# A change to a kernel

A Trainium2 kernel in raw Bass. Each change is traced through the code before it is run; then its result is given, and at the end why.

## The inputs

From the reference program:

~~~python
kernel_name = 'mk_seq_postln_d1_jaxref_r8_5db0ee'
~~~

The reference program's inputs, by name, type and shape:

~~~text
L0_attn_x: float32 [1, 2048, 128]
L0_attn_Wd_q_w: float32 [128, 64]
L0_attn_Wd_q_b: float32 [64]
L0_attn_Wu_q_w: float32 [64, 128]
L0_attn_Wu_q_b: float32 [128]
L0_attn_Wq_r_w: float32 [64, 128]
L0_attn_Wq_r_b: float32 [128]
L0_attn_Wk_r_w: float32 [128, 128]
L0_attn_Wk_r_b: float32 [128]
L0_attn_Wd_kv_w: float32 [128, 64]
L0_attn_Wd_kv_b: float32 [64]
L0_attn_Wu_k_w: float32 [64, 128]
L0_attn_Wu_k_b: float32 [128]
L0_attn_Wu_v_w: float32 [64, 128]
L0_attn_Wu_v_b: float32 [128]
L0_attn_Wo_w: float32 [128, 128]
L0_attn_Wo_b: float32 [128]
L0_ffn_weight: float32 [128, 128]
L0_ffn_bias: float32 [128]
~~~

## The kernel

This version passes the check below. Parts that the changes do not touch are left out, as marked.

~~~python
from contextlib import ExitStack
import numpy as np
import concourse.bass as bass
from concourse import mybir
ALU = mybir.AluOpType
ACT = mybir.ActivationFunctionType
AX = mybir.AxisListType
F32 = mybir.dt.float32
BF16 = mybir.dt.bfloat16
U32 = mybir.dt.uint32
I32 = mybir.dt.int32
P = 128
S = 2048
D = 128
H = 16
HD = D // H
DL = 64
QC = 512
NC = S // QC
QT = QC // P
KC = S // QC
HQ = 4
QROWS = HQ * HD
NQ = H // HQ
KB = S // P
NPART = 3
KROWS = NPART * NPART * HD
MROWS = NPART
VW = 32
STEPS = NQ * KB
LEAD = 4
FILLS = STEPS * HQ
PAIRS = FILLS // 2
BLK = 32
NB = D // BLK
FP6_MAX = 7.5
EPS_Q = 1e-30
EPS_LN = 1e-5
INV_TEMP = 1.0 / float(np.sqrt(H + DL + DL))
E0, R0, PVB, MISC = 0, 2, 6, 7
FIRST_PAIRS = 2 * (KB + LEAD)
ROUNDS = [("q", 0)] + [("k", n) for n in range(NC)] + [("q", n) for n in range(1, NC)]
DVE_ROUNDS = 1 + NC
ROPE_BANKS = ((E0, E0 + 1, PVB), (R0, R0 + 1, R0 + 2))
LAT_BANKS = (R0 + 3, MISC)
MISC_STEP = {"out0": 1, "oT": 4, "wo": 7, "max0": 12, "out1": 17, "max1": 28, "out2": 33, "xT": 39, "ffn": 42,
             "max2": 44, "out3": 49, "max3": 60}
MISC_USE = {name: n for n, name in enumerate(MISC_STEP)}
MISC_FIRST = 2
MISC_N = len(MISC_STEP)
FREE = FILLS - HQ * (KB + LEAD)
START = 2
QUANT_AT = (15, 16, 17, 19, 20, 22, 23, 25, 28, 29, 31, 32, 35)
QUANT_STEPS = len(QUANT_AT)
NEWTON = 12
RSQRT_MAGIC = float(0x5F3759DF)
NORM_GAP = 3
CHAIN_STEPS = NQ + 4 + 4 + 2 + (QUANT_STEPS - 1) + 4 + 4 + 2
TAIL_USE = {"out0": 0, "oT": 1, "wo": 2, "xT": 3, "ffn": 4}
def misc_before(c, name):
    if isinstance(c, int) and c == NC:
        return MISC_FIRST + MISC_N * NC - 1 + TAIL_USE[name]
    return MISC_FIRST + MISC_N * c + MISC_USE[name]
def tiles(ap):
    return ap.rearrange("p (t d) -> p t d", t=QT)
def spread(col, n):
    return col.unsqueeze(2).to_broadcast([P, n, BLK])
class Chain:
    def __init__(self, eng, semaphore, first=0):
        self.eng, self.sem, self.base, self.k = eng, semaphore, first, 0
    def did(self, ins):
        ins.then_inc(self.sem, 1)
        self.k += 1
    def need(self):
        self.eng.wait_ge(self.sem, self.base + self.k)
def build(nc, xT, x_rows, w_down, w_latent, w_kr, bias_cols, wv_bias, wo, wo_bias, w_ffn, ffn_bias,
          cosT, sinT, ones_rows, ident_in, out):
    nc.disable_value_cache = True
    q_parts = nc.dram_tensor("q_parts", (NC * NPART, P, QC), BF16, kind="Internal").ap()
    k_parts = nc.dram_tensor("k_parts", (NC * NPART, P, QC), BF16, kind="Internal").ap()
    with ExitStack() as ctx:
        def sb(name, shape, dt):
            return ctx.enter_context(nc.sbuf_tensor(name, shape, dt))
        def sem(name):
            return ctx.enter_context(nc.semaphore(name))
        KS = sb("KS", [P, NQ, NC, HQ, QC], BF16)
        QS = sb("QS", [P, NQ, HQ, QC], BF16)
        VS = sb("VS", [P, KB, H, VW], F32)
        probs = sb("probs", [P, 2, HQ, QC], F32)
        xT_sb = sb("xT_sb", [P, S], F32)
        lat = sb("lat", [P, S], F32)
        wd_sb = sb("wd_sb", [P, P], F32)
        wl_sb = sb("wl_sb", [P, 3, P], F32)
        wkr_sb = sb("wkr_sb", [P, 2, P], F32)
        bc_sb = sb("bc_sb", [P, 7], F32)
        bv_sb = sb("bv_sb", [1, P], F32)
        ones_row = sb("ones_row", [1, P], F32)
        wo_sb = sb("wo_sb", [P, P], F32)
        brow_sb = sb("brow_sb", [P, 2, P], F32)
        wf_sb = sb("wf_sb", [P, P], F32)
        wfT = sb("wfT", [P, P], F32)
        ident = sb("ident", [P, P], F32)
        identb = sb("identb", [P, P], BF16)
        work = sb("work", [P, 11, QC], F32)
        kq_bf = sb("kq_bf", [P, 2, NPART, QC], BF16)
# ... lines 106 to 122 left out
        blkinv = sb("blkinv", [P, QT * NB], F32)
        cos_sb = probs[:, 0, :, :].rearrange("p a b -> p (a b)")
        sin_sb = probs[:, 1, :, :].rearrange("p a b -> p (a b)")
        outT, o_rows, oT2, xres, r1, x1, qt_buf, qe_buf, qr_buf, xd, y = [work[:, i, :] for i in range(11)]
        xdT = oT2
        ps = ctx.enter_context(nc.psum_tensor("ps", [P, 8, QC], F32))
        down_loaded = sem("down_loaded")
        w_loaded = sem("w_loaded")
        x_loaded = [sem(f"x_loaded{i}") for i in range(NC)]
        table_loaded = [sem(f"table_loaded{i}") for i in range(NC)]
        wf_loaded = sem("wf_loaded")
        late_loaded = sem("late_loaded")
        consts_set = sem("consts_set")
        identb_set = sem("identb_set")
        lat_full = sem("lat_full")
        lat_ready = sem("lat_ready")
        proj_full = sem("proj_full")
        proj_used = sem("proj_used")
        rope_step = sem("rope_step")
        rope_in = sem("rope_in")
# ... lines 143 to 145 left out
        rest1 = sem("rest1")
        part2 = sem("part2")
        part3 = sem("part3")
        stored = sem("stored")
        v_full = sem("v_full")
        v_ready = sem("v_ready")
        wq_ready = sem("wq_ready")
        ones_loaded = sem("ones_loaded")
        k0_loaded = [sem(f"k0_loaded{i}") for i in range(NC)]
        k_loaded = [sem(f"k_loaded{i}") for i in range(NQ)]
        q_loaded = [sem(f"q_loaded{i}") for i in range(NQ)]
        max_loaded = [sem(f"max_loaded{i}") for i in range(NQ)]
        e_full = sem("e_full")
# ... lines 159 to 165 left out
        misc_full = sem("misc_full")
        misc_used = sem("misc_used")
# ... lines 168 to 175 left out
        y_stored = sem("y_stored")
        def bank(i):
            return ps[:, i, :]
        def exp_ring(c, n):
            free = n - FREE
            if isinstance(c, int) and free >= 2:
                return E0 + free % (PVB - E0), PVB - E0
            return E0 + n % 2, 2
        def first_pair(p):
            if p < 2 * KB:
                kc, a = divmod(p, KB // 2)
                return (2 * a, kc), (2 * a + 1, kc)
            mstep, half = divmod(p - 2 * KB, 2)
            return (mstep, 2 * half), (mstep, 2 * half + 1)
        misc_bf = ps[:, MISC, :].bitcast(BF16)[:, 0:P]
        sums = ps[:, MISC, :].rearrange("p (t i w) -> p t i w", t=QT, i=HQ)
        with nc.Block() as block:
            @block.sync
            def _(sp):
                def load_table(s):
                    cols = slice(s * QC, (s + 1) * QC)
                    for table, src in ((cos_sb, cosT), (sin_sb, sinT)):
                        sp.dma_start(table[:, cols], src[:, cols]).then_inc(table_loaded[s], 16)
                def load_x(s):
                    cols = slice(s * QC, (s + 1) * QC)
                    sp.dma_start(xT_sb[:, cols], xT[:, cols]).then_inc(x_loaded[s], 16)
                for dst, src in ((wd_sb[:], w_down), (bc_sb[:], bias_cols)):
                    sp.dma_start(dst, src).then_inc(down_loaded, 16)
                load_x(0)
                for dst, src in ((wl_sb[:], w_latent), (wkr_sb[:], w_kr)):
                    sp.dma_start(dst, src).then_inc(w_loaded, 16)
                load_table(0)
                sp.dma_start(wf_sb[:], w_ffn).then_inc(wf_loaded, 16)
                for s in range(1, NC):
                    load_x(s)
                    load_table(s)
                for dst, src in ((bv_sb[:], wv_bias), (ident[:], ident_in), (wo_sb[:], wo),
                                 (brow_sb[:, 0, :], wo_bias.partition_broadcast(P)),
                                 (brow_sb[:, 1, :], ffn_bias.partition_broadcast(P))):
                    sp.dma_start(dst, src).then_inc(late_loaded, 16)
                sp.dma_start(KS[KROWS:KROWS + MROWS].rearrange("p n c h s -> p (n c h) s"),
                             ones_rows.unsqueeze(1).to_broadcast([MROWS, H * NC, QC])).then_inc(ones_loaded, 16)
                def load_q(chunk, quad):
                    src = q_parts[bass.ds(chunk * NPART, NPART), quad * QROWS:(quad + 1) * QROWS, :]
                    for i in range(NPART):
                        rows = slice(i * NPART * HD, (i + 1) * NPART * HD)
                        sp.dma_start(QS[rows, quad, :, :].rearrange("p h s -> p (h s)"),
                                     src.rearrange("j (d h) s -> j d (h s)", h=HQ)).then_inc(q_loaded[quad], 16)
                def load_k(quad, s, signal):
                    for i in range(NPART):
                        rows = slice(i * NPART * HD, (i + 1) * NPART * HD)
                        src = k_parts[s * NPART + i, quad * QROWS:(quad + 1) * QROWS, :]
                        src = src.rearrange("(d h) s -> d (h s)", h=HQ).unsqueeze(0)
                        sp.dma_start(KS[rows, quad, s, :, :].rearrange("p h s -> p (h s)"),
                                     src.to_broadcast([NPART, HD, HQ * QC])).then_inc(signal, 16)
                for n, (which, s) in enumerate(ROUNDS):
                    dst = (k_parts if which == "k" else q_parts)[s * NPART:(s + 1) * NPART].rearrange("i p s -> p i s")
                    sp.wait_ge(part3, n + 1)
                    sp.dma_start(dst, kq_bf[:, n % 2, :, :]).then_inc(stored, 16)
                    sp.wait_ge(stored, 16 * (n + 1))
                    if n == 0:
# ... lines 237 to 245 left out
                def store_max(quad, misc_uses):
                    sp.wait_ge(misc_used, misc_uses)
                    rows = mT[0:NPART * HQ * QT, :]
                    dst = QS[KROWS:KROWS + NPART, quad, :, :].rearrange("i h (t q) -> i (h t) q", t=QT)
                    sp.dma_start(dst, rows).then_inc(max_loaded[quad], 16)
                store_max(0, MISC_FIRST)
                def store_y(c):
                    sp.wait_ge(y_ready, QT * (c + 1))
                    dst = out[bass.ds(c * QC, QC), :].rearrange("(t p) d -> p t d", p=P)
                    sp.dma_start(dst, tiles(y)).then_inc(y_stored, 16)
                def chunk_steps(c, last):
                    for quad in range(NQ):
                        if not (last and quad == NQ - 1):
                            store_max((quad + 1) % NQ, misc_before(c, f"max{quad}") + 1)
                        if quad == 0:
                            src = x_rows[bass.ds(c * QC, QC), :].rearrange("(t p) d -> p t d", p=P)
                            sp.dma_start(tiles(xres), src).then_inc(xres_loaded, 16)
                        if not last:
                            sp.wait_ge(e_full, FILLS * c + KB * HQ * (quad + 1))
                            load_q(c + 1, quad)
                        if quad == 2:
                            store_y(c)
# ... lines 268 to 273 left out
            def _(pe):
                def latents(s):
                    pe.wait_ge(x_loaded[s], 16)
                    if s >= 2:
                        pe.wait_ge(lat_ready, s - 1)
                    pe.matmul(bank(LAT_BANKS[s % 2]), wd_sb[:], xT_sb[:, s * QC:(s + 1) * QC],
                              start=True, stop=True).then_inc(lat_full, 1)
                def project(n):
                    which, s = ROUNDS[n]
                    cols = slice(s * QC, (s + 1) * QC)
                    if n > DVE_ROUNDS:
                        banks = ROPE_BANKS[0]
                        pe.wait_ge(rope_in, 3 * (n - DVE_ROUNDS))
                    elif n == DVE_ROUNDS:
                        banks = ROPE_BANKS[0]
                        pe.wait_ge(proj_used, n)
                    else:
                        banks = ROPE_BANKS[n % 2]
                        if n >= 2:
                            pe.wait_ge(proj_used, n - 1)
                    pe.wait_ge(lat_ready, s + 1)
                    if which == "k":
                        pe.matmul(bank(banks[0]), wkr_sb[:, 0, :], xT_sb[:, cols], start=True, stop=True)
                        pe.matmul(bank(banks[1]), wkr_sb[:, 1, :], xT_sb[:, cols], start=True, stop=True)
                        mm = pe.matmul(bank(banks[2]), wl_sb[DL:P, 0, :], lat[DL:P, cols], start=True, stop=True)
                    else:
                        pe.matmul(bank(banks[0]), wl_sb[0:DL, 1, :], lat[0:DL, cols], start=True, stop=True)
                        pe.matmul(bank(banks[1]), wl_sb[0:DL, 2, :], lat[0:DL, cols], start=True, stop=True)
                        mm = pe.matmul(bank(banks[2]), wl_sb[0:DL, 0, :], lat[0:DL, cols], start=True, stop=True)
                    mm.then_inc(proj_full, 1)
                def values(g):
                    if g == 0:
                        pe.wait_ge(lat_ready, NC)
                        pe.wait_ge(late_loaded, 16 * 5)
                    else:
                        pe.wait_ge(v_ready, g)
                    for t in range(QT):
                        kb = g * QT + t
                        pe.matmul(ps[:, MISC, t * P:(t + 1) * P], ones_row[:], bv_sb[:], start=True, stop=False)
                        mm = pe.matmul(ps[:, MISC, t * P:(t + 1) * P], lat[DL:P, kb * P:(kb + 1) * P],
                                       wl_sb[DL:P, 1, :], start=False, stop=True)
                    mm.then_inc(v_full, 1)
                pe.wait_ge(down_loaded, 16 * 2)
                latents(0)
                pe.wait_ge(w_loaded, 16 * 2)
                project(0)
                for s in range(NC):
                    if s:
                        latents(s)
                    project(1 + s)
                def max_fill(fill, quad, mstep, kc):
                    head, qt = divmod(mstep, QT)
                    mm = pe.matmul(bank(R0 + fill % 4), QS[0:KROWS, quad, head, qt * P:(qt + 1) * P],
                              KS[0:KROWS, quad, kc, head, :],
                              start=True, stop=True)
                    if fill % 2:
                        mm.then_inc(r_full, 1)
                def max_parts(splits):
                    pe.wait_ge(m_split, splits)
                    pe.transpose(misc_bf, mparts[:], identb[:]).then_inc(misc_full, 1)
                pe.wait_ge(proj_used, NC)
                pe.wait_ge(lat_ready, NC)
                pe.wait_ge(q_loaded[0], 16 * NPART)
                pe.wait_ge(consts_set, 7)
                for p in range(FIRST_PAIRS):
                    if p < 2 * KB and p % (KB // 2) == 0:
                        pe.wait_ge(k0_loaded[p // (KB // 2)], 16 * NPART)
                    if p == 2 * KB:
                        pe.wait_ge(k_loaded[1], 16 * NPART * NC)
                        pe.wait_ge(q_loaded[1], 16 * NPART)
                    if p >= 2:
                        pe.wait_ge(r_used, p - 1)
                    for i, (mstep, kc) in enumerate(first_pair(p)):
                        max_fill(2 * p + i, p // (2 * KB), mstep, kc)
                    if p in (0, 2, 4, 6):
                        values(p // 2)
                    if p in (3, 12, 20):
                        project(DVE_ROUNDS + (3, 12, 20).index(p))
                    if p == 8:
                        pe.wait_ge(v_ready, KB // QT)
                        pe.wait_ge(wq_ready, 1)
                        pe.transpose(ps[:, MISC, 0:P], wf_sb[:], ident[:]).then_inc(misc_full, 1)
                    if p == 2 * KB + 3:
                        pe.wait_ge(identb_set, 1)
                        pe.wait_ge(misc_used, 1)
                        max_parts(4)
                for quad in range(2, NQ):
                    pe.wait_ge(k_loaded[quad], 16 * NPART * NC)
                pe.wait_ge(ones_loaded, 16)
                pe.wait_ge(rope_in, 3 * (len(ROUNDS) - DVE_ROUNDS))
                def misc_job(c, name, splits=None):
                    pe.wait_ge(misc_used, misc_before(c, name))
                    if name.startswith("max"):
                        max_parts(splits)
                    elif name.startswith("out"):
                        pe.wait_ge(out_evac, START + NQ * c + int(name[3]))
                        for t in range(QT):
                            mm = pe.transpose(ps[:, MISC, t * P:(t + 1) * P], outT[:, t * P:(t + 1) * P], ident[:])
                        mm.then_inc(misc_full, 1)
                    elif name in ("oT", "xT"):
                        if name == "xT":
                            pe.wait_ge(xd_ready, c + 1)
                        rows = o_rows if name == "oT" else xd
                        for t in range(QT):
                            mm = pe.transpose(ps[:, MISC, t * P:(t + 1) * P], rows[:, t * P:(t + 1) * P], ident[:])
                        mm.then_inc(misc_full, 1)
                    else:
                        lhs, rhs = (oT2, wo_sb) if name == "wo" else (xdT, wfT)
                        for t in range(QT):
                            cols = slice(t * P, (t + 1) * P)
                            mm = pe.matmul(ps[:, MISC, cols], lhs[:, cols], rhs[:], start=True, stop=True)
                        mm.then_inc(misc_full, 1)
                def product_v(c, j, half):
                    quad, kb = divmod(j, KB)
                    cols = slice(half * QC // 2, (half + 1) * QC // 2) if kb else slice(0, QC)
                    if kb == 0 and half == 1:
                        return
                    if half == 0:
                        pe.wait_ge(e_used, START + FILLS * c + HQ * (j + 1))
                        if kb == 0:
                            pe.wait_ge(out_evac, START + NQ * c + quad)
                    for i in range(HQ):
                        mm = pe.matmul(ps[VW * i:VW * (i + 1), PVB, cols], VS[:, kb, quad * HQ + i, :],
                                       probs[:, j % 2, i, cols], start=(kb == 0), stop=(kb == KB - 1 and half == 1))
                    if kb == 0 or half == 1:
                        mm.then_inc(pv_done, 1)
                def exp_fill(c, j, i):
                    quad, kb = divmod(j, KB)
                    n, kc = HQ * j + i, kb // QT
                    pe.wait_ge(e_used, START + FILLS * c + n + 1 - exp_ring(c, n)[1])
                    pe.matmul(bank(exp_ring(c, n)[0]), KS[0:KROWS + MROWS, quad, kc, i, (kb % QT) * P:(kb % QT + 1) * P],
                              QS[0:KROWS + MROWS, quad, i, :], start=True, stop=True).then_inc(e_full, 1)
                def chunk_steps(c, last):
                    for j in range(STEPS):
                        quad, kb = divmod(j, KB)
                        ahead, mstep = divmod(j + KB + LEAD, KB)
                        with_max = not last or ahead < NQ
                        if last and HQ * j == FREE:
                            pe.wait_ge(r_used, FIRST_PAIRS + PAIRS * c + FREE // 2)
                        if kb == 0:
                            pe.wait_ge(max_loaded[quad], 16 * (c + 1))
                        if with_max and mstep == 0:
                            pe.wait_ge(q_loaded[ahead % NQ], 16 * NPART * (c + 1 + ahead // NQ))
                        for half in range(2):
                            exp_fill(c, j, 2 * half)
                            if with_max:
                                p = 2 * j + half
                                pe.wait_ge(r_used, FIRST_PAIRS + PAIRS * c + p - 1)
                                max_fill(2 * p, ahead % NQ, mstep, 2 * half)
                                max_fill(2 * p + 1, ahead % NQ, mstep, 2 * half + 1)
                            exp_fill(c, j, 2 * half + 1)
                            if j >= 1:
                                product_v(c, j - 1, half)
                        for name, step in MISC_STEP.items():
                            unit = int(name[3]) if name.startswith("max") else 0
                            if step == j and not (last and name.startswith("max") and unit == NQ - 1):
                                misc_job(c, name, 4 * (NQ * c + unit + 2))
                    for half in range(2):
                        product_v(c, STEPS - 1, half)
                pe.wait_ge(consts_set, 7)
                pe.wait_ge(v_ready, KB // QT)
                with pe.Fori(0, NC - 1) as c:
                    chunk_steps(c, False)
                chunk_steps(NC - 1, True)
                for name in TAIL_USE:
                    misc_job(NC, name)
            @block.scalar
            def _(act):
                def latents(s):
                    act.wait_ge(lat_full, s + 1)
                    act.activation(lat[:, s * QC:(s + 1) * QC], bank(LAT_BANKS[s % 2]), ACT.Identity,
                                   bias=bc_sb[:, 0:1]).then_inc(lat_ready, 1)
                def first_part(n):
                    act.wait_ge(qk_ready, n + 1)
                    if n >= 2:
                        act.wait_ge(stored, 16 * (n - 1))
                    act.copy(kq_bf[:, n % 2, 0, :], work[:, 4 + n % 2, :]).then_inc(part1, 1)
                def second_part(n):
                    act.wait_ge(rest1, n + 1)
                    act.copy(kq_bf[:, n % 2, 1, :], work[:, 6 + n % 2, :]).then_inc(part2, 1)
                def values(g):
                    act.wait_ge(v_full, g + 1)
                    act.wait_ge(consts_set, 7)
                    act.copy(VS[:, g * QT:(g + 1) * QT, :, 0:HD],
                             bank(MISC).rearrange("p (t h d) -> p t h d", t=QT, h=H)).then_inc(v_ready, 1)
                def rope_inputs(n):
                    act.wait_ge(proj_full, n + 1)
                    for i, (col, dst) in enumerate(((2, 2), (3, 8), (1, 4))):
                        act.activation(work[:, dst + n % 2, :], bank(ROPE_BANKS[0][i]), ACT.Identity,
                                       bias=bc_sb[:, col:col + 1]).then_inc(rope_in, 1)
                act.wait_ge(down_loaded, 16 * 2)
                latents(0)
                for n in range(DVE_ROUNDS):
                    if n + 1 < NC:
                        latents(n + 1)
                    if n:
                        second_part(n - 1)
                    first_part(n)
                second_part(DVE_ROUNDS - 1)
                values(0)
                values(1)
                rope_inputs(DVE_ROUNDS)
                values(2)
                values(3)
                act.wait_ge(misc_full, 1)
                act.copy(wfT[:], ps[:, MISC, 0:P]).then_inc(misc_used, 1)
                for n in range(DVE_ROUNDS, len(ROUNDS)):
                    if n > DVE_ROUNDS:
                        rope_inputs(n)
                    first_part(n)
                    second_part(n)
                act.wait_ge(misc_full, 2)
                act.copy(mT[:], misc_bf).then_inc(misc_used, 1)
                def evacuate(c, quad):
                    act.wait_ge(pv_done, START + STEPS * c + KB * (quad + 1))
                    act.wait_ge(misc_full, misc_before(c, f"out{quad}") + 1)
                    act.copy(outT, bank(PVB)).then_inc(out_evac, 1)
                def misc_out(c, name):
                    act.wait_ge(misc_full, misc_before(c, name) + 1)
                    if name.startswith("max"):
                        quad = int(name[3])
                        act.wait_ge(max_loaded[quad], 16 * (c + 1))
                        act.copy(mT[:], misc_bf).then_inc(misc_used, 1)
                    else:
                        act.copy(oT2 if name == "oT" else xdT, bank(MISC)).then_inc(misc_used, 1)
                def chunk_steps(c, last):
                    for j in range(STEPS):
                        quad, kb = divmod(j, KB)
                        act.wait_ge(pv_done, START + STEPS * c + j - 1)
                        for i in range(HQ):
                            n = HQ * j + i
                            act.wait_ge(e_full, FILLS * c + n + 1)
                            act.activation(probs[:, j % 2, i, :], bank(exp_ring(c, n)[0]), ACT.Exp,
                                           scale=INV_TEMP).then_inc(e_used, 1)
                        if kb == 0 and quad > 0:
                            evacuate(c, quad - 1)
                        for name, step in MISC_STEP.items():
                            if step + 1 == j and (name in ("oT", "xT") or name.startswith("max")):
                                if not (last and name == "max3"):
                                    misc_out(c, name)
                    evacuate(c, NQ - 1)
# ... lines 515 to 520 left out
            def _(dve):
# ... lines 522 to 524 left out
                    def blocks(ap):
                        return ap.rearrange("p (n b) -> p n b", b=BLK)
# ... lines 527 to 548 left out
                    elif k == 10:
                        chain.did(dve.tensor_tensor(d, d, e, ALU.mult))
                    elif k == 11:
                        chain.did(dve.scalar_tensor_tensor(r, d, -0.125, r, ALU.mult, ALU.add))
                    else:
                        dve.tensor_tensor(blocks(q), blocks(r), spread(sc, n), ALU.mult).then_inc(done, 1)
                dve.wait_ge(wf_loaded, 16)
                wchain = Chain(dve, dve_step)
                for k in range(QUANT_STEPS):
                    quantise_step(wchain, k, wf_sb[:], y[:, 0:P], y[:, P:2 * P], y[:, 2 * P:3 * P],
                                  y[:, 3 * P:4 * P], wf_sb[:], NB, wq_ready)
                chain = Chain(dve, rope_step)
                dve.wait_ge(down_loaded, 16 * 2)
                for n in range(DVE_ROUNDS):
# ... lines 563 to 567 left out
                    dve.wait_ge(table_loaded[s], 16 * 2)
                    dve.wait_ge(proj_full, n + 1)
                    if n >= 2:
                        dve.wait_ge(rest1, n - 1)
# ... lines 572 to 577 left out
                    dve.scalar_tensor_tensor(work[:, 2 + b, :], bank(banks[2]), bc_sb[:, plain:plain + 1],
                                             work[:, 2 + b, :], ALU.add, ALU.add).then_inc(proj_used, 1)
                    dve.wait_ge(proj_used, n + 1)
                    dve.tensor_tensor(work[:, 4 + b, :], work[:, 2 + b, :], work[:, 8 + b, :],
                                      ALU.add).then_inc(qk_ready, 1)
                def max_step(pair, before, parity, mstep):
                    half = pair % 2
                    dve.wait_ge(r_full, before + pair + 1)
                    dve.tensor_reduce(pmax[:, parity, mstep, 2 * half:2 * half + 2],
                                      ps[:, R0 + 2 * half:R0 + 2 * half + 2, :], AX.X, ALU.max).then_inc(r_used, 1)
                def unit_max(parity, used, splits):
                    dve.wait_ge(r_used, used)
                    if splits is not None:
                        dve.wait_ge(m_split, splits)
                    dve.tensor_reduce(negm[:], pmax[:, parity, :, :], AX.X, ALU.max, negate=True).then_inc(neg_ready, 1)
                for p in range(FIRST_PAIRS):
                    (m0, kc0), (m1, kc1) = first_pair(p)
# ... lines 595 to 602 left out
                def attn_rows(c, name):
                    quad = (int(name[3]) - 1) % NQ
                    dve.wait_ge(misc_full, misc_before(c, name) + 1)
                    chain.did(dve.reciprocal(rowsum_inv[:], sums[:, :, :, HD]))
                    chain.need()
                    dst = o_rows.rearrange("p (t n i d) -> p t n i d", t=QT, n=NQ, i=HQ)[:, :, quad, :, :]
                    dve.tensor_tensor(dst, sums[:, :, :, 0:HD],
                                      rowsum_inv[:].unsqueeze(3).to_broadcast([P, QT, HQ, HD]),
                                      ALU.mult).then_inc(misc_used, 1)
                def add_residual(c, name, src, dst):
                    dve.wait_ge(misc_full, misc_before(c, name) + 1)
                    dve.tensor_tensor(dst, bank(MISC), src, ALU.add).then_inc(misc_used, 1)
                def norm_step(c, k, name, src, dst, done=None):
# ... lines 616 to 624 left out
                    elif k == 2:
# ... lines 626 to 629 left out
                        dve.tensor_scalar(rstd[:].bitcast(I32), var_eps[:].bitcast(I32), -0.5, RSQRT_MAGIC,
                                          ALU.mult, ALU.add).then_inc(guess_ready, 1)
                    else:
                        dve.wait_ge(newton_step, NEWTON * (2 * c + (1 if name == "wo" else 2)))
                        for t in range(QT):
                            cols = slice(t * P, (t + 1) * P)
# ... lines 636 to 641 left out
                def after_attention(c, j):
                    for name, step in MISC_STEP.items():
                        if name.startswith("out") and j == step + 1 and not (c_is_tail(c) and name != "out0"):
                            attn_rows(c, name)
                    wo_at, ffn_at = MISC_STEP["wo"] + 1, MISC_STEP["ffn"] + 1
                    if j == wo_at:
                        dve.wait_ge(bias_added, 2 * c + 1)
                        add_residual(c, "wo", xres, r1)
                    if wo_at < j <= wo_at + 3:
                        norm_step(c, j - wo_at - 1, "wo", r1, x1)
                    if j == wo_at + 3 + NORM_GAP:
                        norm_step(c, 3, "wo", r1, x1, x1_ready)
                    if j in QUANT_AT:
                        k = QUANT_AT.index(j)
                        if k == 0:
                            dve.wait_ge(x1_ready, QT * (c + 1))
                        quantise_step(chain, k, x1, qt_buf, qe_buf, qr_buf, xd, xd, QT * NB, xd_ready)
                    if j == ffn_at:
                        dve.wait_ge(bias_added, 2 * c + 2)
                        add_residual(c, "ffn", r1, qt_buf)
                    if ffn_at < j <= ffn_at + 3:
                        norm_step(c, j - ffn_at - 1, "ffn", qt_buf, y)
                    if j == ffn_at + 3 + NORM_GAP:
                        dve.wait_ge(y_stored, START + 16 * c)
                        norm_step(c, 3, "ffn", qt_buf, y, y_ready)
                def c_is_tail(c):
                    return isinstance(c, int) and c == NC
                def chunk_steps(c, last):
                    for j in range(STEPS):
                        ahead, mstep = divmod(j + KB + LEAD, KB)
                        if j in (MISC_STEP["wo"] + 3, MISC_STEP["ffn"] + 3):
                            chain.need()
                        if not last or ahead < NQ:
                            for half in range(2):
                                max_step(2 * j + half, FIRST_PAIRS + PAIRS * c, ahead % 2, mstep)
                            if mstep == KB - 1:
                                unit_max(ahead % 2, FIRST_PAIRS + PAIRS * c + 2 * (j + 1), 4 * (NQ * c + ahead))
                        after_attention(c, j)
                dve.wait_ge(consts_set, 7)
                wsteps = wchain.k
                with dve.Fori(0, NC - 1) as c:
                    chain = Chain(dve, dve_step, wsteps + CHAIN_STEPS * c)
                    chunk_steps(c, False)
                    assert chain.k == CHAIN_STEPS, chain.k
                chain = Chain(dve, dve_step, wsteps + CHAIN_STEPS * (NC - 1))
                chunk_steps(NC - 1, True)
                chain = Chain(dve, dve_step, wsteps + CHAIN_STEPS * NC)
                for j in range(STEPS):
                    after_attention(NC, j)
            @block.gpsimd
            def _(pool):
                pool.memset(VS[:], 0.0).then_inc(consts_set, 1)
                pool.memset(ones_row[:], 1.0).then_inc(consts_set, 1)
                pool.wait_ge(consts_set, 1)
                pool.memset(VS[:, :, :, HD:HD + 1], 1.0).then_inc(consts_set, 1)
                pool.memset(work[:, 0:2, :], 1.0).then_inc(consts_set, 1)
                for i, first in enumerate((e_used, pv_done, out_evac, y_stored)):
                    pool.memset(start_sb[:, i:i + 1], 0.0).then_inc(first, START)
                pool.memset(zeros[:], 0.0).then_inc(consts_set, 1)
                pool.memset(three_halves[:], 1.5).then_inc(consts_set, 1)
                pool.memset(mparts[:], 0.0).then_inc(consts_set, 1)
                def split(n):
                    b = n % 2
                    pool.wait_ge(part1, n + 1)
                    if n >= 2:
                        pool.wait_ge(part2, n - 1)
                    pool.tensor_tensor(work[:, 6 + b, :], work[:, 4 + b, :], kq_bf[:, b, 0, :],
                                       ALU.subtract).then_inc(rest1, 1)
                    pool.wait_ge(part2, n + 1)
                    pool.wait_ge(rest1, n + 1)
                    pool.tensor_tensor(kq_bf[:, b, 2, :], work[:, 6 + b, :], kq_bf[:, b, 1, :],
                                       ALU.subtract).then_inc(part3, 1)
                for n in range(DVE_ROUNDS):
                    split(n)
                pool.wait_ge(late_loaded, 16 * 5)
                pool.tensor_copy(identb[:], ident[:]).then_inc(identb_set, 1)
                for n in range(DVE_ROUNDS, len(ROUNDS)):
                    s, b, done = ROUNDS[n][1], n % 2, n - DVE_ROUNDS
                    cols = slice(s * QC, (s + 1) * QC)
                    pool.wait_ge(table_loaded[s], 16 * 2)
                    pool.wait_ge(rope_in, 3 * (done + 1))
                    pool.tensor_tensor(work[:, 2 + b, :], work[:, 2 + b, :], cos_sb[:, cols],
                                       ALU.mult).then_inc(pool_rope, 1)
# ... lines 725 to 727 left out
                    pool.tensor_tensor(work[:, 4 + b, :], work[:, 4 + b, :], work[:, 2 + b, :],
                                       ALU.add).then_inc(pool_rope, 1)
                    pool.wait_ge(pool_rope, 3 * done + 3)
                    pool.tensor_tensor(work[:, 4 + b, :], work[:, 4 + b, :], work[:, 8 + b, :],
                                       ALU.add).then_inc(qk_ready, 1)
                    split(n)
                def mpart(i):
                    return mparts[:, i * HQ * QT:(i + 1) * HQ * QT]
                pool.wait_ge(consts_set, 7)
                def split_max(unit, misc_uses):
                    pool.wait_ge(neg_ready, unit + 1)
                    pool.wait_ge(misc_full, misc_uses)
                    pool.tensor_tensor(mpart(0), negm[:], zeros[:], ALU.add).then_inc(m_split, 1)
                    pool.wait_ge(m_split, 4 * unit + 1)
                    pool.tensor_tensor(negr[:], negm[:], mpart(0), ALU.subtract).then_inc(m_split, 1)
                    pool.wait_ge(m_split, 4 * unit + 2)
                    pool.tensor_tensor(mpart(1), negr[:], zeros[:], ALU.add).then_inc(m_split, 1)
                    pool.wait_ge(m_split, 4 * unit + 3)
                    pool.tensor_tensor(mpart(2), negr[:], mpart(1), ALU.subtract).then_inc(m_split, 1)
                split_max(0, 0)
                def newton(run):
                    pool.wait_ge(guess_ready, run + 1)
                    for k in range(0, NEWTON, 4):
                        if k:
                            pool.wait_ge(newton_step, NEWTON * run + k)
                        pool.tensor_tensor(nt[:], rstd[:], rstd[:], ALU.mult).then_inc(newton_step, 1)
                        pool.wait_ge(newton_step, NEWTON * run + k + 1)
                        pool.tensor_tensor(nt[:], nt[:], neg_half[:], ALU.mult).then_inc(newton_step, 1)
                        pool.wait_ge(newton_step, NEWTON * run + k + 2)
                        pool.tensor_tensor(nt[:], nt[:], three_halves[:], ALU.add).then_inc(newton_step, 1)
                        pool.wait_ge(newton_step, NEWTON * run + k + 3)
                        pool.tensor_tensor(rstd[:], rstd[:], nt[:], ALU.mult).then_inc(newton_step, 1)
                def add_bias(c, second):
                    if second:
                        pool.wait_ge(x1_ready, QT * (c + 1))
                    else:
                        pool.wait_ge(xres_loaded, 16 * (c + 1))
                    src, dst = (x1, r1) if second else (xres, xres)
                    pool.tensor_tensor(tiles(dst), tiles(src), brow_sb[:, int(second), :].unsqueeze(1).to_broadcast([P, QT, P]),
                                       ALU.add).then_inc(bias_added, 1)
                def chunk_steps(c, last):
                    add_bias(c, False)
                    split_max(NQ * c + 1, misc_before(c, "max0"))
                    newton(2 * c)
                    add_bias(c, True)
                    split_max(NQ * c + 2, misc_before(c, "max1"))
                    split_max(NQ * c + 3, misc_before(c, "max2"))
                    newton(2 * c + 1)
                    if not last:
                        split_max(NQ * c + 4, misc_before(c, "max3"))
# ... lines 778 to 784 left out
def kernel(**inputs):
# ... lines 786 to 794 left out
    bias_cols = np.stack([np.concatenate([a["Wd_q_b"], a["Wd_kv_b"]]), a["Wu_q_b"][order], a["Wq_r_b"][order],
                          a["Wq_r_b"][turned], a["Wu_k_b"][order], a["Wk_r_b"][order], a["Wk_r_b"][turned]], 1)
# ... lines 797 to 799 left out
    sign = np.where(order % 2 == 0, -1.0, 1.0).astype(np.float32)[:, None]
    arrays = {
        "xT": x.T, "x_rows": x,
        "w_down": np.concatenate([a["Wd_q_w"], a["Wd_kv_w"]], 1),
        "w_latent": w_latent,
        "w_kr": np.stack([a["Wk_r_w"][:, order], a["Wk_r_w"][:, turned]], 1),
        "bias_cols": bias_cols, "wv_bias": a["Wu_v_b"].reshape(1, D), "wo": a["Wo_w"], "wo_bias": a["Wo_b"],
        "w_ffn": a["L0_ffn_weight"], "ffn_bias": a["L0_ffn_bias"],
        "cosT": np.cos(angle), "sinT": np.sin(angle) * sign,
        "ones_rows": np.ones((MROWS, QC), mybir.dt.np(BF16)),
        "ident_in": np.eye(P, dtype=np.float32),
    }
    arrays = {k: np.ascontiguousarray(v) for k, v in arrays.items()}
    nc = bacc.Bacc("TRN2", target_bir_lowering=False, num_devices=1)
    args = [nc.dram_tensor(k, v.shape, mybir.dt.from_np(v.dtype), kind="ExternalInput").ap()
            for k, v in arrays.items()]
    out = nc.dram_tensor("out", (S + QC, D), F32, kind="ExternalOutput").ap()
# ... lines 817 to 820 left out
~~~

## The check

Each version is built for the chip and then run in the instruction-level simulator with its race detector on. The run must end, and the outputs must be finite and agree with the reference within bounds. A version can fail by a data race, a semaphore race, a deadlock, NaN or inf, wrong values, a read of memory that it has not written, or a refusal by the build. The simulator fills memory that was never written with NaN and refuses most reads of bytes that still belong to an earlier tile. The race detector takes semaphore waits and drains, with what follows from them, as order. Queue order serves between TensorE's matmuls and transposes, except in the row-tile case below; on another engine it does not order a compute instruction's write after an earlier compute instruction's read, whatever the distance. It also counts as data races, when nothing orders them, two engines on one PSUM bank and 32-partition quadrant, reads included; two matmuls from different row tiles of one tiling mode into one bank and quadrant; and two Pool instructions in which different Q7 cores both read or both write the same 16 partitions, the cores being counted from each operand's start partition. A wait on an engine's compute instruction covers its earlier compute instructions. Most reads of SBUF or PSUM bytes last written under another tensor's name are refused, padding included.

## Change 1, to the kernel above

~~~diff
--- before.py
+++ after.py
@@ -40,7 +40,8 @@
 E0, R0, PVB, MISC = 0, 2, 6, 7
 FIRST_PAIRS = 2 * (KB + LEAD)
 ROUNDS = [("q", 0)] + [("k", n) for n in range(NC)] + [("q", n) for n in range(1, NC)]
-DVE_ROUNDS = 1 + NC
+DVE_ROUNDS = 2 + NC
+WARM_UP = 16
 ROPE_BANKS = ((E0, E0 + 1, PVB), (R0, R0 + 1, R0 + 2))
 LAT_BANKS = (R0 + 3, MISC)
 MISC_STEP = {"out0": 1, "oT": 4, "wo": 7, "max0": 12, "out1": 17, "max1": 28, "out2": 33, "xT": 39, "ffn": 42,
@@ -93,8 +94,7 @@
         wl_sb = sb("wl_sb", [P, 3, P], F32)
         wkr_sb = sb("wkr_sb", [P, 2, P], F32)
         bc_sb = sb("bc_sb", [P, 7], F32)
-        bv_sb = sb("bv_sb", [1, P], F32)
-        ones_row = sb("ones_row", [1, P], F32)
+        bv_sb = sb("bv_sb", [P, P], F32)
         wo_sb = sb("wo_sb", [P, P], F32)
         brow_sb = sb("brow_sb", [P, 2, P], F32)
         wf_sb = sb("wf_sb", [P, P], F32)
@@ -126,6 +126,7 @@
         outT, o_rows, oT2, xres, r1, x1, qt_buf, qe_buf, qr_buf, xd, y = [work[:, i, :] for i in range(11)]
         xdT = oT2
         ps = ctx.enter_context(nc.psum_tensor("ps", [P, 8, QC], F32))
+        warm_set = sem("warm_set")
         down_loaded = sem("down_loaded")
         w_loaded = sem("w_loaded")
         x_loaded = [sem(f"x_loaded{i}") for i in range(NC)]
@@ -149,6 +150,7 @@
         stored = sem("stored")
         v_full = sem("v_full")
         v_ready = sem("v_ready")
+        v_biased = sem("v_biased")
         wq_ready = sem("wq_ready")
         ones_loaded = sem("ones_loaded")
         k0_loaded = [sem(f"k0_loaded{i}") for i in range(NC)]
@@ -209,7 +211,7 @@
                 for s in range(1, NC):
                     load_x(s)
                     load_table(s)
-                for dst, src in ((bv_sb[:], wv_bias), (ident[:], ident_in), (wo_sb[:], wo),
+                for dst, src in ((bv_sb[:], wv_bias.partition_broadcast(P)), (ident[:], ident_in), (wo_sb[:], wo),
                                  (brow_sb[:, 0, :], wo_bias.partition_broadcast(P)),
                                  (brow_sb[:, 1, :], ffn_bias.partition_broadcast(P))):
                     sp.dma_start(dst, src).then_inc(late_loaded, 16)
@@ -279,48 +281,56 @@
                     pe.matmul(bank(LAT_BANKS[s % 2]), wd_sb[:], xT_sb[:, s * QC:(s + 1) * QC],
                               start=True, stop=True).then_inc(lat_full, 1)
                 def project(n):
+                    for i in range(3):
+                        product(n, i)
+                def product(n, i):
                     which, s = ROUNDS[n]
                     cols = slice(s * QC, (s + 1) * QC)
-                    if n > DVE_ROUNDS:
-                        banks = ROPE_BANKS[0]
-                        pe.wait_ge(rope_in, 3 * (n - DVE_ROUNDS))
-                    elif n == DVE_ROUNDS:
-                        banks = ROPE_BANKS[0]
-                        pe.wait_ge(proj_used, n)
+                    banks = ROPE_BANKS[n % 2] if n < DVE_ROUNDS else ROPE_BANKS[0]
+                    if i == 0:
+                        pe.wait_ge(lat_ready, s + 1)
+                        if n > DVE_ROUNDS:
+                            pe.wait_ge(rope_in, 3 * (n - DVE_ROUNDS))
+                        elif n == DVE_ROUNDS:
+                            pe.wait_ge(proj_used, n)
+                        elif n >= 2:
+                            pe.wait_ge(proj_used, n - 1)
+                    if which == "q":
+                        mm = pe.matmul(bank(banks[i]), wl_sb[0:DL, (i + 1) % 3, :], lat[0:DL, cols], start=True, stop=True)
+                    elif i < 2:
+                        mm = pe.matmul(bank(banks[i]), wkr_sb[:, i, :], xT_sb[:, cols], start=True, stop=True)
                     else:
-                        banks = ROPE_BANKS[n % 2]
-                        if n >= 2:
-                            pe.wait_ge(proj_used, n - 1)
-                    pe.wait_ge(lat_ready, s + 1)
-                    if which == "k":
-                        pe.matmul(bank(banks[0]), wkr_sb[:, 0, :], xT_sb[:, cols], start=True, stop=True)
-                        pe.matmul(bank(banks[1]), wkr_sb[:, 1, :], xT_sb[:, cols], start=True, stop=True)
-                        mm = pe.matmul(bank(banks[2]), wl_sb[DL:P, 0, :], lat[DL:P, cols], start=True, stop=True)
-                    else:
-                        pe.matmul(bank(banks[0]), wl_sb[0:DL, 1, :], lat[0:DL, cols], start=True, stop=True)
-                        pe.matmul(bank(banks[1]), wl_sb[0:DL, 2, :], lat[0:DL, cols], start=True, stop=True)
-                        mm = pe.matmul(bank(banks[2]), wl_sb[0:DL, 0, :], lat[0:DL, cols], start=True, stop=True)
-                    mm.then_inc(proj_full, 1)
+                        mm = pe.matmul(bank(banks[i]), wl_sb[DL:P, 0, :], lat[DL:P, cols], start=True, stop=True)
+                    if i == 2:
+                        mm.then_inc(proj_full, 1)
                 def values(g):
-                    if g == 0:
-                        pe.wait_ge(lat_ready, NC)
-                        pe.wait_ge(late_loaded, 16 * 5)
-                    else:
+                    pe.wait_ge(lat_ready, NC)
+                    if g:
                         pe.wait_ge(v_ready, g)
                     for t in range(QT):
                         kb = g * QT + t
-                        pe.matmul(ps[:, MISC, t * P:(t + 1) * P], ones_row[:], bv_sb[:], start=True, stop=False)
                         mm = pe.matmul(ps[:, MISC, t * P:(t + 1) * P], lat[DL:P, kb * P:(kb + 1) * P],
-                                       wl_sb[DL:P, 1, :], start=False, stop=True)
+                                       wl_sb[DL:P, 1, :], start=True, stop=True)
                     mm.then_inc(v_full, 1)
+                pe.wait_ge(warm_set, 1)
+                for _ in range(WARM_UP):
+                    pe.matmul(bank(MISC), kq_bf[:, 0, 0, 0:P], kq_bf[:, 0, 0, :], start=True, stop=True)
                 pe.wait_ge(down_loaded, 16 * 2)
                 latents(0)
                 pe.wait_ge(w_loaded, 16 * 2)
                 project(0)
-                for s in range(NC):
-                    if s:
-                        latents(s)
-                    project(1 + s)
+                latents(1)
+                project(1)
+                latents(2)
+                latents(3)
+                project(2)
+                values(0)
+                project(3)
+                values(1)
+                project(4)
+                values(2)
+                project(5)
+                values(3)
                 def max_fill(fill, quad, mstep, kc):
                     head, qt = divmod(mstep, QT)
                     mm = pe.matmul(bank(R0 + fill % 4), QS[0:KROWS, quad, head, qt * P:(qt + 1) * P],
@@ -331,10 +341,10 @@
                 def max_parts(splits):
                     pe.wait_ge(m_split, splits)
                     pe.transpose(misc_bf, mparts[:], identb[:]).then_inc(misc_full, 1)
-                pe.wait_ge(proj_used, NC)
+                pe.wait_ge(proj_used, DVE_ROUNDS)
                 pe.wait_ge(lat_ready, NC)
                 pe.wait_ge(q_loaded[0], 16 * NPART)
-                pe.wait_ge(consts_set, 7)
+                pe.wait_ge(consts_set, 6)
                 for p in range(FIRST_PAIRS):
                     if p < 2 * KB and p % (KB // 2) == 0:
                         pe.wait_ge(k0_loaded[p // (KB // 2)], 16 * NPART)
@@ -345,13 +355,13 @@
                         pe.wait_ge(r_used, p - 1)
                     for i, (mstep, kc) in enumerate(first_pair(p)):
                         max_fill(2 * p + i, p // (2 * KB), mstep, kc)
-                    if p in (0, 2, 4, 6):
-                        values(p // 2)
-                    if p in (3, 12, 20):
-                        project(DVE_ROUNDS + (3, 12, 20).index(p))
+                    for n, first in ((DVE_ROUNDS, 1), (DVE_ROUNDS + 1, 13)):
+                        if p in (first, first + 2, first + 4):
+                            product(n, (p - first) // 2)
                     if p == 8:
                         pe.wait_ge(v_ready, KB // QT)
                         pe.wait_ge(wq_ready, 1)
+                        pe.wait_ge(late_loaded, 16 * 5)
                         pe.transpose(ps[:, MISC, 0:P], wf_sb[:], ident[:]).then_inc(misc_full, 1)
                     if p == 2 * KB + 3:
                         pe.wait_ge(identb_set, 1)
@@ -430,8 +440,8 @@
                                 misc_job(c, name, 4 * (NQ * c + unit + 2))
                     for half in range(2):
                         product_v(c, STEPS - 1, half)
-                pe.wait_ge(consts_set, 7)
-                pe.wait_ge(v_ready, KB // QT)
+                pe.wait_ge(consts_set, 6)
+                pe.wait_ge(v_biased, KB // QT)
                 with pe.Fori(0, NC - 1) as c:
                     chunk_steps(c, False)
                 chunk_steps(NC - 1, True)
@@ -453,7 +463,7 @@
                     act.copy(kq_bf[:, n % 2, 1, :], work[:, 6 + n % 2, :]).then_inc(part2, 1)
                 def values(g):
                     act.wait_ge(v_full, g + 1)
-                    act.wait_ge(consts_set, 7)
+                    act.wait_ge(consts_set, 6)
                     act.copy(VS[:, g * QT:(g + 1) * QT, :, 0:HD],
                              bank(MISC).rearrange("p (t h d) -> p t h d", t=QT, h=H)).then_inc(v_ready, 1)
                 def rope_inputs(n):
@@ -463,18 +473,16 @@
                                        bias=bc_sb[:, col:col + 1]).then_inc(rope_in, 1)
                 act.wait_ge(down_loaded, 16 * 2)
                 latents(0)
-                for n in range(DVE_ROUNDS):
-                    if n + 1 < NC:
-                        latents(n + 1)
-                    if n:
-                        second_part(n - 1)
+                latents(1)
+                latents(2)
+                first_part(0)
+                second_part(0)
+                latents(3)
+                for n in range(1, DVE_ROUNDS):
                     first_part(n)
-                second_part(DVE_ROUNDS - 1)
-                values(0)
-                values(1)
-                rope_inputs(DVE_ROUNDS)
-                values(2)
-                values(3)
+                    second_part(n)
+                    if n >= 2:
+                        values(n - 2)
                 act.wait_ge(misc_full, 1)
                 act.copy(wfT[:], ps[:, MISC, 0:P]).then_inc(misc_used, 1)
                 for n in range(DVE_ROUNDS, len(ROUNDS)):
@@ -552,6 +560,7 @@
                         chain.did(dve.scalar_tensor_tensor(r, d, -0.125, r, ALU.mult, ALU.add))
                     else:
                         dve.tensor_tensor(blocks(q), blocks(r), spread(sc, n), ALU.mult).then_inc(done, 1)
+                dve.memset(kq_bf[:, 0, 0, :], 0.0).then_inc(warm_set, 1)
                 dve.wait_ge(wf_loaded, 16)
                 wchain = Chain(dve, dve_step)
                 for k in range(QUANT_STEPS):
@@ -677,7 +686,7 @@
                             if mstep == KB - 1:
                                 unit_max(ahead % 2, FIRST_PAIRS + PAIRS * c + 2 * (j + 1), 4 * (NQ * c + ahead))
                         after_attention(c, j)
-                dve.wait_ge(consts_set, 7)
+                dve.wait_ge(consts_set, 6)
                 wsteps = wchain.k
                 with dve.Fori(0, NC - 1) as c:
                     chain = Chain(dve, dve_step, wsteps + CHAIN_STEPS * c)
@@ -691,7 +700,6 @@
             @block.gpsimd
             def _(pool):
                 pool.memset(VS[:], 0.0).then_inc(consts_set, 1)
-                pool.memset(ones_row[:], 1.0).then_inc(consts_set, 1)
                 pool.wait_ge(consts_set, 1)
                 pool.memset(VS[:, :, :, HD:HD + 1], 1.0).then_inc(consts_set, 1)
                 pool.memset(work[:, 0:2, :], 1.0).then_inc(consts_set, 1)
@@ -715,6 +723,11 @@
                     split(n)
                 pool.wait_ge(late_loaded, 16 * 5)
                 pool.tensor_copy(identb[:], ident[:]).then_inc(identb_set, 1)
+                def value_bias(g):
+                    pool.wait_ge(v_ready, g + 1)
+                    cols = VS[:, g * QT:(g + 1) * QT, :, 0:HD]
+                    bias = bv_sb[:].rearrange("p (h d) -> p h d", h=H).unsqueeze(1)
+                    pool.tensor_tensor(cols, cols, bias.to_broadcast([P, QT, H, HD]), ALU.add).then_inc(v_biased, 1)
                 for n in range(DVE_ROUNDS, len(ROUNDS)):
                     s, b, done = ROUNDS[n][1], n % 2, n - DVE_ROUNDS
                     cols = slice(s * QC, (s + 1) * QC)
@@ -731,9 +744,11 @@
                     pool.tensor_tensor(work[:, 4 + b, :], work[:, 4 + b, :], work[:, 8 + b, :],
                                        ALU.add).then_inc(qk_ready, 1)
                     split(n)
+                for g in range(KB // QT):
+                    value_bias(g)
                 def mpart(i):
                     return mparts[:, i * HQ * QT:(i + 1) * HQ * QT]
-                pool.wait_ge(consts_set, 7)
+                pool.wait_ge(consts_set, 6)
                 def split_max(unit, misc_uses):
                     pool.wait_ge(neg_ready, unit + 1)
                     pool.wait_ge(misc_full, misc_uses)
@@ -803,7 +818,7 @@
         "w_down": np.concatenate([a["Wd_q_w"], a["Wd_kv_w"]], 1),
         "w_latent": w_latent,
         "w_kr": np.stack([a["Wk_r_w"][:, order], a["Wk_r_w"][:, turned]], 1),
-        "bias_cols": bias_cols, "wv_bias": a["Wu_v_b"].reshape(1, D), "wo": a["Wo_w"], "wo_bias": a["Wo_b"],
+        "bias_cols": bias_cols, "wv_bias": a["Wu_v_b"], "wo": a["Wo_w"], "wo_bias": a["Wo_b"],
         "w_ffn": a["L0_ffn_weight"], "ffn_bias": a["L0_ffn_bias"],
         "cosT": np.cos(angle), "sinT": np.sin(angle) * sign,
         "ones_rows": np.ones((MROWS, QC), mybir.dt.np(BF16)),
~~~

### Trace

1. The diff, hunk by hunk.
   - `DVE_ROUNDS` goes from 5 to 6 and `WARM_UP = 16` is new.
   - `bv_sb` becomes [P, P] and `ones_row` is removed.
   - Semaphores `warm_set` and `v_biased` are added.
   - The `bv_sb` load now broadcasts `wv_bias` over partitions.
   - PE: `project` splits into `product(n, i)`. `values` loses its bias matmul and its `late_loaded` wait. Sixteen warm-up matmuls write bank 7 (MISC). The prologue order is new.
   - PE max phase: the wait becomes `proj_used >= DVE_ROUNDS`. Products are placed at p = 1, 3, 5 and 13, 15, 17. `late_loaded` is waited at p = 8. The `consts_set` waits drop to 6, and `v_biased` replaces `v_ready` before the chunks.
   - ACT: a new order of latents, parts and values, with `rope_inputs(DVE_ROUNDS)` removed.
   - DVE: a memset of `kq_bf[:, 0, 0, :]` increments `warm_set`, and `consts_set` is awaited at 6.
   - Pool: the `ones_row` memset goes and `value_bias` is added. On the host, `wv_bias` becomes 1-D.

2. Rounds. `ROUNDS` is q0, k0, k1, k2, k3, q1, q2, q3, with indices 0 to 7. DVE now takes 0 to 5. ACT and Pool take 6 and 7.

3. `consts_set`. Pool increments it for VS, the VS ones column, work[:, 0:2], zeros, three_halves and mparts, which makes 6. The four `start_sb` memsets signal other semaphores. Every wait of 6 can be met. `wait_ge(consts_set, 1)` now follows only the VS memset, so it covers that write.

4. Warm-up. The DVE memset precedes `warm_set`, and PE waits for 1 before reading `kq_bf[:, 0, 0, :]`, so the bytes are written. Can ACT's `first_part(0)` overwrite them while PE still reads? It waits `qk_ready >= 1`, which DVE raises after `proj_full >= 1`, which PE raises on project(0), behind the warm-up matmuls. The Trainium skill states that matmuls complete in program order. Bank 7 is next written by `latents(1)`, also PE and also full rows. No engine reads the warm-up result.

5. Bank 7 after that. `latents(3)` waits `lat_ready >= 2`, so ACT has read `latents(1)`. `values(0)` waits `lat_ready >= 4`, so `latents(3)` has been read. `values(1..3)` wait `v_ready >= g`. All four matmuls of a `values` call use row tile 64 and disjoint columns. Each has start=True, and the skill's PSUM page says first_mm clears bits and not data, so finished column slices survive.

6. Row tiles in bank 6 and bank 4. Round 0 writes bank 6 with rows 0:64 and round 2 with rows 64:128. Between them stands `proj_used >= 1`, which follows DVE's reads. Round 4 to round 6 in bank 6 is separated by `proj_used >= 6`. Round 3 (rows 64:128) to round 5 (rows 0:64) in bank 4 is separated by `proj_used >= 4`.

7. Prologue progress. PE issues latents 0, project 0, latents 1, project 1, latents 2 (needs `lat_ready` 1), latents 3 (needs 2), then project 2 (needs `proj_used` 1). ACT runs latents 0 to 2, then the parts of round 0, then latents 3. Round 0 needs `proj_full` 1, DVE and Pool split(0), none of which waits for latents 3. `values(0)` on PE then gets `lat_ready` 4. `values(1)` needs ACT's `values(0)`, which sits after round 2's parts; project(2) has already been issued. `values(3)` needs `v_ready` 3, after ACT's round 4, and project(4) is already issued. The same pattern carries through project(5), so rounds 0 to 5 finish: `qk_ready` reaches 6, `rest1`, `part2` and `part3` reach 6, and `v_ready` reaches 4 after ACT's `values(3)` at n = 5.

8. Max phase start. PE waits `proj_used` 6, met by six DVE rounds. `product(6, 0)` at p = 1 takes the `n == DVE_ROUNDS` branch, waiting `proj_used` 6. At p = 5 `product(6, 2)` raises `proj_full` to 7. At p = 8 the transpose needs `v_ready` 4, `wq_ready` 1 and `late_loaded` 80, all of which have earlier producers, and `misc_full` becomes 1.

9. ACT after the values. It copies `wfT`, then runs the unchanged loop:
   `for n in range(DVE_ROUNDS, len(ROUNDS)):` / `if n > DVE_ROUNDS:` / `rope_inputs(n)` / `first_part(n)`.
   Which call produces round 6's inputs? Before the change the first ACT round was covered by the explicit `rope_inputs(DVE_ROUNDS)` between `values(1)` and `values(2)`, and the guard skipped it in the loop. The diff deletes that call, and no hunk touches the guard: the ACT hunk ends at the `for` line. At n = 6 the test 6 > 6 is false, so `rope_inputs(6)` is never called.

10. Consequence. ACT goes to `first_part(6)`: `act.wait_ge(qk_ready, 7)`. DVE supplied only 6 increments. The seventh comes from Pool's round 6, which first executes `pool.wait_ge(rope_in, 3 * (done + 1))`, that is 3. The only printed increment of `rope_in` is in ACT's `rope_inputs`, so it stays at 0. Could a left-out line raise it? The omitted Pool lines 725 to 727 come after this wait, and the omitted ACT lines 515 to 520 come after the blocked point. In the passing code `rope_in` reached 9 from three calls against the wait `3 * (8 - 5)` = 9, so the ACT calls account for the whole count.

11. The spread of the stall. ACT waits for Pool and Pool waits for ACT. PE reaches `product(7, 0)` at p = 13 and waits `rope_in >= 3`. SP waits `part3 >= 7`. DVE runs out of `r_full` increments. No engine can proceed.

12. The remaining places. `bv_sb` as [P, P] is loaded by a partition broadcast and read by Pool after `late_loaded` 80, which Pool awaits before `identb`. `value_bias` waits for `v_ready` and works on SBUF only, which is legal for Pool. PE's chunk wait on `v_biased` 4 matches four increments. These lie past the stall. `norm_step`, `quantise_step` and `kernel` are partly left out, and nothing here rests on them.

13. Weighing. Warm-up, bank reuse and the prologue order each close on a printed wait. The missing `rope_inputs(6)` blocks ACT and Pool on every schedule, and no race was found ahead of it. The forecast is that the run hangs with ACT on `qk_ready` 7 and Pool on `rope_in` 3.

Verdict before the run: it deadlocks (chance of passing: 3 in 100).

### Result

The version deadlocked.

~~~text
DeadlockException: Deadlock detected!
simulate(): machine quiescent with 37 timeline(s) still parked — deadlock:
  core 0 I-139: parked on SemWait { wait: SyncWait { sync_type: semaphore, id: 126, ant_name: Some("part3"), wait_mode: sem_ge_imm, wait_value: Some(7), wait_reg: None }, receive_overhead_ns: 0 }
  core 0 I-509: parked on SemWait { wait: SyncWait { sync_type: semaphore, id: 120, ant_name: Some("rope_in"), wait_mode: sem_ge_imm, wait_value: Some(3), wait_reg: None }, receive_overhead_ns: 29 }
  core 0 I-5548: parked on SemWait { wait: SyncWait { sync_type: semaphore, id: 122, ant_name: Some("qk_ready"), wait_mode: sem_ge_imm, wait_value: Some(7), wait_reg: None }, receive_overhead_ns: 4 }
  core 0 I-8243: parked on SemWait { wait: SyncWait { sync_type: semaphore, id: 151, ant_name: Some("r_full"), wait_mode: sem_ge_imm, wait_value: Some(15), wait_reg: None }, receive_overhead_ns: 7 }
[cut]
~~~

## Trying a fix

Steps 9 to 11 found it: the uncalled `rope_inputs(6)` leaves `rope_in` short of 3, so `qk_ready` 7 and `part3` 7 never come; `r_full` stops at 14 against DVE's 15. The list is cut. Dropping ACT's stale guard supplies rounds 6 and 7.

~~~diff
--- before.py
+++ after.py
@@ -487,6 +487,5 @@
                 act.copy(wfT[:], ps[:, MISC, 0:P]).then_inc(misc_used, 1)
                 for n in range(DVE_ROUNDS, len(ROUNDS)):
-                    if n > DVE_ROUNDS:
-                        rope_inputs(n)
+                    rope_inputs(n)
                     first_part(n)
                     second_part(n)
~~~

Two calls now raise `rope_in` to 6, which matches PE's `3 * (8 - 6)` and Pool's waits of 3 and 6. Round 6 needs `proj_full` 7 from p = 5 and `misc_full` 1 from p = 8, both ahead of PE's wait at p = 13. `second_part(4)` orders the reuse of `work[:, 4, :]`. The later `value_bias` path has not run yet, and left-out lines remain a small risk. Chance of passing: 90 in 100.

The patched version passed the check.

The run confirms the cause and carries rounds 6 and 7, `value_bias` and the chunks through the check; it is no chip run. The patch cures the fault and takes back no part of the change. Calling `rope_inputs(DVE_ROUNDS)` ahead of the `wfT` wait, with the guard kept, should also do by the printed waits.

## Why change 1 failed

The rule is from the code: every awaited value needs its increments. A chip would hang too; the Trainium skill's page on debugging hangs names unsatisfiable semaphore waits as a cause.

The trace in hindsight. The forecast was right. Step 9 decided it by setting the deleted call beside the untouched guard, and step 10 traced the circular wait, rightly placing the left-out Pool and ACT lines after the blocked points. The first run bears out steps 7 and 8 as far as PE's stop at p = 13. The `value_bias` calls and PE's `v_biased` wait of step 12 lay past the stall, while the load of `bv_sb` and the `late_loaded` wait came before it; the patched version ran through all of them and passed, so the check found no second fault there.

To carry over. When a change moves or removes a call that increments a semaphore, such as the explicit first call that a loop's guard was written to skip, recount the calls per round and compare the semaphore's total increments with every wait on it.
